# A change to a kernel

A Trainium2 kernel in raw Bass. Each change is traced through the code before it is run; then its result is given, and at the end why.

## The inputs

From the reference program:

~~~python
kernel_name = 'mk_hybrid_d1_jaxref_r8_52dbc0'
~~~

The reference program's inputs, by name, type and shape:

~~~text
L0_attn_a_x: float32 [4, 1024, 128]
L0_attn_a_Wq: float32 [128, 128]
L0_attn_a_Wk: float32 [128, 128]
L0_attn_a_Wv: float32 [128, 128]
L0_attn_a_Wo: float32 [128, 128]
L0_attn_b_ln_g: float32 [128]
L0_attn_b_ln_b: float32 [128]
L0_attn_b_W_in: float32 [128, 512]
L0_attn_b_conv_w: float32 [256, 4]
L0_attn_b_conv_b: float32 [256]
L0_attn_b_W_xp: float32 [256, 40]
L0_attn_b_W_dt: float32 [8, 256]
L0_attn_b_b_dt: float32 [256]
L0_attn_b_A_log: float32 [256, 16]
L0_attn_b_D_param: float32 [256]
L0_attn_b_W_out: float32 [256, 128]
L0_attn_b_res_scale: float32 [1]
L0_ffn_k0: bool [256, 512]
L0_ffn_k1: bool [512, 512]
L0_ffn_k2: bool [512, 128]
L0_ffn_s0: float32 []
L0_ffn_s1: float32 []
L0_ffn_s2: float32 []
~~~

## The kernel

This version passes the check below. Parts that the changes do not touch are left out, as marked.

~~~python
from contextlib import ExitStack
import numpy as np
import concourse.bass as bass
from concourse import mybir
F32 = mybir.dt.float32
BF16 = mybir.dt.bfloat16
F16 = mybir.dt.float16
U8 = mybir.dt.uint8
ALU = mybir.AluOpType
ACT = mybir.ActivationFunctionType
AX = mybir.AxisListType
NB, T, C, NH, HD = 4, 1024, 128, 16, 8
E2, NS, KC, RK = 2, 16, 4, 8
EPS = 1e-5
NEG = -1e30
CONST = {}
_at = 0
for _name, _n in (("ident", 128), ("e4", 128), ("e32", 32), ("hmask", 4), ("qmask", 4), ("idmod", 32), ("hsel", 128)):
    CONST[_name] = (_at, _n)
    _at += _n
NCONST = _at
NMASK = 3 * 512
def constants():
    out = np.zeros((128, NCONST + NMASK), np.float32)
    def put(name, a):
        at, n = CONST[name]
        out[: a.shape[0], at:at + n] = a.reshape(a.shape[0], n)
    p = np.arange(128)
    put("ident", np.eye(128, dtype=np.float32))
    q, k = np.arange(32)[:, None], np.arange(64)[None, :]
    win = np.where((k <= q + 32) & (k >= q + 1), 0.0, NEG)
    first = np.where((k <= q + 32) & (k >= q + 1) & (k >= 32), 0.0, NEG)
    r, c = np.arange(32)[:, None], np.arange(32)[None, :]
    stride = np.where((r // 16 == c // 16) & (c % 16 < r % 16), 0.0, NEG)
    head = np.concatenate([first] + [win] * 7, 1)
    rest = np.concatenate([win] * 8, 1)
    far = np.concatenate([stride] * 16, 1)
    out[:, NCONST:] = np.tile(np.concatenate([head, rest, far], 1), (4, 1))
    put("e4", (p[:, None] % 32 == p[None, :] % 32).astype(np.float32))
    put("e32", (p[:, None] % 32 == np.arange(32)[None, :]).astype(np.float32))
    put("hmask", (p[:, None] // 32 == np.arange(4)[None, :]).astype(np.float32))
    put("qmask", ((p[:, None] // 8 % 4 == np.arange(4)[None, :]) * float(HD) ** -0.5).astype(np.float32))
    put("idmod", (p[:96, None] % 32 == np.arange(32)[None, :]).astype(np.float32))
    put("hsel", (np.arange(16)[:, None] == p[None, :] // 8).astype(np.float32))
    return out
class Tok:
    def __init__(self, eng):
        self.eng, self.used, self.sem, self.value = eng, False, None, 0
def size(ap):
    n = 1
    for d in ap.shape[1:]:
        n *= d
    return n
class Costs:
    def __init__(self, name):
        self.name = name
    def plain(self, out, *_, **k):
        per, base = {"vector": (1.04, 60), "scalar": (0.84, 90), "gpsimd": (1.0, 100)}[self.name]
        return base + per * size(out)
    tensor_copy = tensor_scalar = scalar_tensor_tensor = tensor_tensor_scan = copy = activation = memset = bn_aggr = plain
    def bn_stats(self, out, in_):
        return self.plain(in_)
    def tensor_reduce(self, out, in_, *_):
        return self.plain(in_)
    def reciprocal(self, out, in_):
        return 60 + 6.3 * size(out)
    def tensor_tensor(self, out, a, b, op):
        if self.name == "gpsimd":
            return 100 + (169 if op == ALU.pow else 2.25) * size(out)
        return self.plain(out)
    def matmul(self, out, lhsT, rhs, **k):
        wide, load = max(64, size(rhs)) / 2.4, size(lhsT) / 1.2
        return 2 * max(2 * wide, load) if rhs.dtype == F32 else max(wide, load)
    def transpose(self, out, in_, ident):
        return 110
    def dma_start(self, *_, **k):
        return 2000
    def preload_act_table_set(self, *_):
        return 1300
class Queue:
    ENGINES = ("tensor", "vector", "scalar", "gpsimd", "sync")
    AFTER = {"tensor": 200, "vector": 80, "scalar": 120, "gpsimd": 100, "sync": 0}
    def __init__(self):
        self.streams, self.now = {}, None
        self.ops = {e: [] for e in self.ENGINES}
        self.costs = {e: Costs(e) for e in self.ENGINES}
    def stream(self, name):
        self.now = self.streams.setdefault(name, {e: [] for e in self.ENGINES})
    def add(self, eng, fn, waits, dma=False):
        tok = Tok(eng)
        tok.dma = dma
        flat, stack = [], [waits]
        while stack:
            w = stack.pop()
# ... lines 95 to 102 left out
        free = {e: 0.0 for e in self.ENGINES}
        done = {}
        at = {(s, e): 0 for s in self.streams for e in self.ENGINES}
# ... lines 106 to 131 left out
    def number(self, sem_of_engine, new_sem):
        for e, ops in self.ops.items():
            n = 0
            for _, _, tok in ops:
                if tok.dma:
                    tok.sem, tok.value = new_sem(), 16
                elif tok.used:
                    n += 1
                    tok.sem, tok.value = sem_of_engine[e], n
    def write(self, name, eng):
        seen = {}
        for waits, fn, tok in self.ops[name]:
# ... lines 144 to 153 left out
            if tok.dma:
                ins.then_inc(tok.sem, 16)
            elif tok.used:
                ins.then_inc(tok.sem, 1)
class Slots:
    def __init__(self, bufs):
        self.bufs, self.n, self.last, self.held = bufs, 0, [[] for _ in bufs], set()
    def take(self):
        i = self.n % len(self.bufs)
        self.n += 1
        assert i not in self.held
        self.held.add(i)
        w, self.last[i] = self.last[i], []
        return i, self.bufs[i], w
    def free(self, i, *toks):
        self.held.discard(i)
        self.last[i].extend(toks)
def hybrid_block(nc, ins, out):
    ctx = ExitStack()
    with ctx:
        def sb(name, shape, dt=F32):
            return ctx.enter_context(nc.sbuf_tensor(name, shape, dt))
# ... lines 176 to 178 left out
        q.stream("weights")
        def pe(fn, *w):
            return q.add("tensor", fn, w)
        def dv(fn, *w):
            return q.add("vector", fn, w)
        def ac(fn, *w):
            return q.add("scalar", fn, w)
        def po(fn, *w):
            return q.add("gpsimd", fn, w)
        def dma(fn, *w):
            return q.add("sync", fn, w, dma=True)
        banks = [ctx.enter_context(nc.psum_tensor(f"ps{i}", [128, 512], F32)) for i in range(8)]
        PA, PF, PM = Slots(banks[0:3]), Slots(banks[3:4]), Slots(banks[4:8])
        cst = sb("cst", [128, NCONST])
        def const(name, rows=128):
            at, n = CONST[name]
            return cst[0:rows, at:at + n]
        ident = const("ident")
        hmask = const("hmask")
        e32 = const("e32")
        masks = sb("masks", [128, 3, 512], BF16)
        e4 = sb("e4", [128, 128], BF16)
        idm = sb("idm", [96, 32], BF16)
        X = sb("X", [128, NB * 8, C])
        WT = sb("WT", [128, 4, 128])
        Win = sb("Win", [128, 512])
        Wk = sb("Wk", [128, KC, 256])
        Wxr = sb("Wxr", [128, 2, 40])
        Wx = sb("Wx", [128, 2, 104])
# ... lines 208 to 222 left out
        G = Slots([sb(f"g{i}", [128, 2, 512]) for i in range(4)])
        dA = Slots([sb(f"dA{i}", [128, 2, 512]) for i in range(2)])
        def flat(t):
            return t[:, :, :].rearrange("p a n -> p (a n)")
        mraw0, mraw1 = flat(G.bufs[0]), flat(G.bufs[1])
# ... lines 228 to 233 left out
        kt = flat(dA.bufs[1])[:, 0:512]
        def load(dst, src):
            def go(e):
                with nc.allow_non_contiguous_dma(reason="small vectors"):
                    return e.dma_start(dst, src)
            return dma(go)
        l_x = [None] * NB
        def load_x(b):
            l_x[b] = load(X[:, 8 * b:8 * b + 8, :], ins["x"][b].rearrange("(i p) c -> p i c", p=128))
        load_x(0)
        l_cst = load(cst[:, :], ins["consts"][:, 0:NCONST])
        l_m = [load(mraw0, ins["consts"][:, NCONST:NCONST + 1024]), load(mraw1[:, 0:512], ins["consts"][:, NCONST + 1024:])]
        l_w = [load(Wraw[:, i, :], ins[n]) for i, n in enumerate(("Wq", "Wk", "Wv", "Wo"))]
        l_s = [load(vec[:, 9 + i:10 + i], ins[f"s{i}"].to_broadcast((128, 1))) for i in range(3)]
        l_k0 = load(k0r, ins["k0"].rearrange("(a p) n -> p a n", p=128))
        l_k1 = load(k1r, ins["k1"].rearrange("(a p) n -> p a n", p=128))
        l_k2 = load(k2r, ins["k2"].rearrange("(a p) n -> p a n", p=128))
        l_win = load(Win[:, :], ins["W_in"])
        l_cw = load(cwr, ins["conv_w"].rearrange("(o e) k -> o (e k)", o=1).to_broadcast((128, 256 * KC)))
        l_wx = load(Wxr[:, :, :], ins["W_xp"].rearrange("(a p) n -> p a n", p=128))
        l_wdt = load(Wdt[96:104, :], ins["W_dt"])
        l_wo = load(Wout[:, :, :], ins["W_out"].rearrange("(a p) n -> p a n", p=128))
        l_al = load(Al[:, :, :], ins["A_log"].rearrange("(a p) n -> p a n", p=128))
# ... lines 257 to 260 left out
        for b in range(1, NB):
            load_x(b)
        mk_ = masks[:, :, :].rearrange("p a n -> p (a n)")
        c_mask = [dv(lambda e: e.tensor_copy(mk_[:, 0:1024], mraw0), l_m[0]), dv(lambda e: e.tensor_copy(mk_[:, 1024:1536], mraw1[:, 0:512]), l_m[1])]
        c_e4 = po(lambda e: e.tensor_scalar(e4[:, :], const("e4"), 1.0, None, ALU.mult), l_cst)
        c_sel = dv(lambda e: e.tensor_copy(idm[:, :], const("idmod", 96)), l_cst)
        c_expo = po(lambda e: e.memset(expo[:, :], -0.5))
        i, bank, w = PA.take()
        for j in range(4):
            t_w = pe(lambda e, j=j, bank=bank: e.transpose(bank[:, 128 * j:128 * j + 128], Wraw[:, j, :], ident), l_w[j], l_cst, w)
# ... lines 271 to 279 left out
        FS = fsc[:, 3:4]
# ... lines 281 to 286 left out
        c_w2 = dv(lambda e: e.tensor_scalar(w2[:, :, :].rearrange("p a n -> p (a n)"), kraw[:, 3072:3584],
                                            2.0, 1.0, ALU.mult, ALU.subtract), l_k2)
        cwv = cwr.rearrange("p (e k) -> p k e", k=KC)
        c_wk = dv(lambda e: e.tensor_tensor(Wk[:, :, :], cwv, Win[:, 0:256].unsqueeze(1).to_broadcast((128, KC, 256)), ALU.mult),
                  l_win, l_cw)
        G.free(0, c_mask)
        G.free(1, c_mask)
        G.free(2, c_wk)
        G.free(3, c_w0, c_w1, c_w2)
        dA.free(1, c_w0)
# ... lines 297 to 300 left out
        xready = [[l_x[b]] for b in range(NB)]
        small = {n: [Slots([sb(f"{n}{k}", [128] + d)]) for k, d in (("st", [8, 6]), ("mv", [8, 2]), ("rs", [2, 8]))]
                 for n in STAGES}
        LNA = Slots([sb("lna", [128, 8, C])])
        LNF = Slots([sb("lnf", [128, 4, C])])
        LNM = Slots([sb("lnm", [128, 8, C])])
        aT = sb("aT", [128, 32 + T])
        KT = sb("KT", [128, 32 + T])
        aP = sb("aP", [128, T])
        QT = sb("QT", [128, T])
        QM = Slots([sb(f"qm{i}", [128, 8, 4, 32]) for i in range(2)])
        V1 = Slots([sb("v1", [128, 4, 2, 4, 33])])
        V2 = Slots([sb("v2", [128, 4, 4, 4, 33])])
        Sx = Slots([sb(f"sx{i}", [128, 512]) for i in range(2)])
        PT = Slots([sb(f"pt{i}", [128, 4, 128]) for i in range(2)])
        mx = Slots([sb(f"mx{i}", [128, 16]) for i in range(4)])
        OM = Slots([sb(f"om{i}", [128, 16, 4, 32]) for i in range(1)])
        LM = Slots([sb(f"lm{i}", [128, 2, 16, 4, 4]) for i in range(1)])
        far = sb("far", [128, T])
        farc = sb("farc", [16, 2, T])
        near = Slots([sb(f"near{i}", [128, 256]) for i in range(1)])
        nearc = Slots([sb(f"nearc{i}", [16, 2, 256]) for i in range(1)])
        tmp = sb("tmp", [128, 2, 256])
        tmc = sb("tmc", [16, 4, 256])
        FA = Slots([sb(f"fa{i}", [128, 2, 512], F16) for i in range(1)])
# ... lines 326 to 332 left out
        BC = sb("BC", [96, T], BF16)
        hl = sb("hl", [128, 2, NS])
        z = [po(lambda e: e.memset(aT[:, 0:32], 0.0)), po(lambda e: e.memset(KT[:, 0:32], 0.0)),
             po(lambda e: e.memset(xnT[:, 0:4], 0.0)), po(lambda e: e.memset(hl[:, :, :], 0.0))]
        ones = []
        for v, n in ((V1.bufs[0], 2), (V2.bufs[0], 4)):
            zv = po(lambda e, v=v: e.memset(v[:, :, :, :, :], 0.0))
            r = 128 // n
            ones += [dv(lambda e, k=k, v=v, r=r: e.memset(v[r * k:r * k + r, :, k, :, 32], 1.0), zv) for k in range(n)]
        c_z = z + ones
        def norm(name, src, n, ready, dst, dwait):
            st, mv, rs = small[name]
            i1, s_, w1_ = st.take()
# ... lines 346 to 363 left out
        def attention(b):
            q.stream("attention")
            S = state
# ... lines 367 to 378 left out
            aPd = [po(lambda e, g=g: e.tensor_scalar(
                aP[:, 512 * g:512 * g + 512].rearrange("p (r j) -> p r j", j=16),
                aT[:, 32:32 + T].rearrange("p (j r) -> p r j", r=64)[:, 32 * g:32 * g + 32, :], 1.0, 0.0, ALU.mult, ALU.add),
                cp, S["attn_in"]) for g in range(2)]
            LNA.free(il, *tr)
            qk_done, q_done, k_done = [], [], []
            for h in range(2):
                i, bank, w = PA.take()
                t = pe(lambda e, h=h, bank=bank: e.matmul(bank[:, :], WT[:, 0, :], aT[:, 32 + 512 * h:544 + 512 * h], start=True, stop=True),
                       c_wt, cp, w)
# ... lines 389 to 391 left out
                PA.free(i, c)
                i, bank, w = PA.take()
                t = pe(lambda e, h=h, bank=bank: e.matmul(bank[:, :], WT[:, 1, :], aT[:, 32 + 512 * h:544 + 512 * h], start=True, stop=True), w)
                qk_done.append(t)
                c = ac(lambda e, h=h, bank=bank: e.copy(KT[:, 32 + 512 * h:544 + 512 * h], bank[:, :]), t, S["qk"], c_z)
                k_done.append(c)
                PA.free(i, c)
            aw = aT[:, :]
            def values(kind, g, cp=cp):
                i, bank, w = PA.take()
                iv, V, wv = (V1, V2)[kind].take()
                for k in range(4):
                    m = 4 * g + k
                    if kind:
                        t = pe(lambda e, k=k, m=m, bank=bank: e.matmul(
                            bank[:, 128 * k:128 * k + 128], aP[:, 128 * m:128 * m + 128], WT[:, 2, :], start=True, stop=True), aPd, w)
                        continue
                    for s in range(2):
                        t = pe(lambda e, k=k, m=m, s=s, bank=bank: e.matmul(
                            bank[64 * s:64 * s + 64, 128 * k:128 * k + 128],
                            aw[:, 64 * m + 32 * s:64 * m + 32 * s + 64], WT[:, 2, :], start=True, stop=True), cp, w)
                qk_done.append(t)
                r = (64, 32)[kind]
                vs = [ac(lambda e, s=s: e.copy(V[r * s:r * s + r, :, s, :, 0:32],
                                               bank[r * s:r * s + r, :].rearrange("p (k a d) -> p k a d", k=4, a=4)), t, wv, c_z)
                      for s in range(128 // r)]
                PA.free(i, *vs)
                return iv, V, vs
            Qs = QT[:, :].rearrange("p (j r) -> p r j", r=64)
            qmask = const("qmask")
            Ks = KT[:, 32:32 + T].rearrange("p (j r) -> p r j", r=64)
            s_last, farm, merged, atts, q_read = [], [], [], [], []
            for kind in (1, 0):
                nq, kw, nw = ((8, 64, 2), (16, 32, 4))[kind]
                for g in range((4, 2)[kind]):
                    io, om, wo_ = OM.take()
                    im, lm, wm_ = LM.take()
                    iv, V, v_done = values(kind, g)
                    qm, qm_done = [], []
                    for s in range(nq // 8):
                        iq, qt, wq = QM.take()
                        at = nq * g + 8 * s
                        qm.append((iq, qt))
                        for j in range(4):
# ... lines 436 to 438 left out
                            else:
                                src = QT[:, 32 * at:32 * at + 256].rearrange("p (a n) -> p a n", n=32)
                                dst = qt[:, :, j, :]
                            qm_done.append(po(lambda e, src=src, dst=dst, j=j: e.tensor_scalar(dst, src, qmask[:, j:j + 1], 0.0, ALU.mult, ALU.add),
                                              q_done, wq, l_cst))
                    q_read += qm_done
                    packed, tails, reads = [], [], []
                    for hg in range(4):
                        q.stream(f"heads{hg % 2}")
                        r0 = 32 * hg
                        i, bank, w = PA.take()
                        mk = 2 if kind else (0 if g == 0 else 1)
                        pe(lambda e, r0=r0, mk=mk, bank=bank: e.matmul(bank[:, :], e4[r0:r0 + 32, :], masks[r0:r0 + 32, mk, :], start=True,
                                                                      stop=False, skip_group_check=True), c_mask, c_e4, w)
                        for k in range(nq):
                            m = nq * g + k
                            lq = qm[k // 8][1][r0:r0 + 32, k % 8, :, :].rearrange("p a n -> p (a n)")
                            if kind == 0:
                                rk = KT[r0:r0 + 32, 32 * m:32 * m + 64]
                            else:
                                rk = Ks[r0:r0 + 32, 2 * m:2 * m + 2, :]
                            t = pe(lambda e, lq=lq, rk=rk, k=k, kw=kw, nq=nq, bank=bank: e.matmul(
                                bank[:, kw * k:kw * k + kw], lq, rk, start=False, stop=(k == nq - 1), skip_group_check=True), qm_done, k_done)
                        s_last.append(t)
                        reads.append(t)
                        ix, mm, wx_ = mx.take()
                        sv = bank[:, :].rearrange("p (a k) -> p a k", k=kw)
                        t = dv(lambda e, mm=mm, sv=sv, nq=nq: e.tensor_reduce(mm[:, 0:nq], sv, AX.X, ALU.max), t, wx_)
                        isx, sx, ws_ = Sx.take()
                        t2 = dv(lambda e, mm=mm, sv=sv, sx=sx, nq=nq, kw=kw: e.tensor_tensor(
                            sx[:, :].rearrange("p (a k) -> p a k", k=kw), sv, mm[:, 0:nq].unsqueeze(2).to_broadcast((128, nq, kw)),
                            ALU.subtract), t, ws_)
                        PA.free(i, t2)
                        pk = dv(lambda e, mm=mm, lm=lm, hg=hg, nq=nq: e.tensor_tensor(
                            lm[:, 1, 0:nq, hg, :], mm[:, 0:nq].unsqueeze(2).to_broadcast((128, nq, 4)),
                            hmask.unsqueeze(1).to_broadcast((128, nq, 4)), ALU.mult), t, wm_)
                        mx.free(ix, pk, t2)
                        packed.append(pk)
                        t3 = ac(lambda e, sx=sx: e.activation(sx[:, :], sx[:, :], ACT.Exp), t2)
                        i, bank, w = PA.take()
                        for k in range(4):
                            t4 = pe(lambda e, k=k, bank=bank, sx=sx: e.transpose(bank[:, 128 * k:128 * k + 128], sx[:, 128 * k:128 * k + 128], ident),
                                    t3, w)
                        Sx.free(isx, t4)
                        ip, pt, wp_ = PT.take()
                        t5 = ac(lambda e, pt=pt, bank=bank: e.copy(pt[:, :, :].rearrange("p a n -> p (a n)"), bank[:, :]), t4, wp_)
                        PA.free(i, t5)
                        per = (4, 2)[kind]
                        for o in range(4 // per):
                            i, bank, w = PA.take()
                            for k in range(per):
                                kk = per * o + k
                                t6 = pe(lambda e, k=k, kk=kk, bank=bank, pt=pt, g=g, hg=hg, nw=nw, V=V: e.matmul(
                                    bank[:, 33 * nw * k:33 * nw * (k + 1)], pt[:, kk, :], V[:, kk, :, hg, :], start=True, stop=True),
                                    t5, v_done, w)
                            ov = bank[:, 0:33 * nw * per].rearrange("p (a n) -> p a n", n=33)
                            a0, na = nw * per * o, nw * per
                            t7 = dv(lambda e, ov=ov, om=om, a0=a0, na=na, hg=hg: e.tensor_tensor(
                                om[:, a0:a0 + na, hg, :].rearrange("p a (h d) -> p a h d", h=4), ov[:, :, 0:32].rearrange("p a (h d) -> p a h d", h=4),
                                hmask.unsqueeze(1).unsqueeze(3).to_broadcast((128, na, 4, 8)), ALU.mult), t6, wo_)
                            t8 = dv(lambda e, ov=ov, lm=lm, a0=a0, na=na, hg=hg: e.tensor_tensor(
                                lm[:, 0, a0:a0 + na, hg, :], ov[:, :, 32:33].to_broadcast((128, na, 4)),
                                hmask.unsqueeze(1).to_broadcast((128, na, 4)), ALU.mult), t6, wm_)
                            PA.free(i, t7, t8)
                            packed += [t7, t8]
                        PT.free(ip, t6)
                        tails.append(t6)
                    q.stream("attention")
                    (V1, V2)[kind].free(iv, *tails)
                    for iq, _ in qm:
                        QM.free(iq, *reads)
                    done = []
                    for s in range(nq // 8):
                        i1, b1, wa = PA.take()
                        i2, b2, wb = PA.take()
                        for k in range(8):
                            a = 8 * s + k
                            t1 = pe(lambda e, k=k, a=a, b1=b1, om=om: e.matmul(
                                b1[:, 32 * k:32 * k + 32], om[:, a, :, :].rearrange("p a n -> p (a n)"), e32, start=True, stop=True), packed, wa)
                        for x in range(2):
                            for k in range(8):
                                a = 8 * s + k
                                t2 = pe(lambda e, k=k, a=a, x=x, b2=b2, lm=lm: e.matmul(
                                    b2[0:16, 256 * x + 32 * k:256 * x + 32 * k + 32], lm[:, x, a, :, :].rearrange("p a b -> p (a b)"),
                                    e32, start=True, stop=True), wb)
                        at = nq * g + 8 * s
                        if kind == 0:
                            olm = []
                            inr, nr, wn = near.take()
                            inc, nc_, wnc = nearc.take()
                            c1 = ac(lambda e, nr=nr, b1=b1: e.copy(nr[:, :], b1[:, 0:256]), t1, wn)
                            c2 = ac(lambda e, nc_=nc_, b2=b2: e.copy(nc_[:, :, :].rearrange("p a n -> p (a n)"), b2[0:16, :]), t2, wnc)
                            olm += [c1, c2]
                        else:
                            dst = far[:, :].rearrange("p (j r) -> p r j", r=64)[:, 2 * at:2 * at + 16, :]
                            v1 = b1[:, 0:256].rearrange("p (r j) -> p r j", j=16)
                            c1 = ac(lambda e, dst=dst, v1=v1: e.copy(dst, v1), t1, S["olm"])
                            dsc = farc[:, :, :].rearrange("p a (j r) -> p a r j", r=64)[:, :, 2 * at:2 * at + 16, :]
                            v2 = b2[0:16, :].rearrange("p (a r j) -> p a r j", a=2, j=16)
                            for x in range(2):
                                c2 = ac(lambda e, x=x, dsc=dsc, v2=v2: e.copy(dsc[:, x, :, :], v2[:, x, :, :]), t2, S["olm"])
                                farm.append(c2)
                            farm.append(c1)
                        PA.free(i1, c1)
                        PA.free(i2, c2)
                        done += [t1, t2]
                    OM.free(io, *done)
                    LM.free(im, *done)
                    if kind:
                        continue
                    cols = slice(256 * g, 256 * g + 256)
                    L1, M1 = nc_[:, 0, :], nc_[:, 1, :]
                    L2, M2 = farc[:, 0, cols], farc[:, 1, cols]
# ... lines 552 to 565 left out
                    ATT = tmp[:, 0, :]
# ... lines 567 to 580 left out
                    S["tmp"] = [t, f7]
            S["attn_in"] = qk_done + aPd
            S["qk"] = s_last + q_read
            S["olm"] = merged
            xready[b] = atts
        def ffn(b):
# ... lines 587 to 644 left out
        def mamba(b):
            q.stream("mamba")
            S = state
# ... lines 648 to 665 left out
            for h in range(2):
                for eb in range(2):
                    i, bank, w = PM.take()
                    t = pe(lambda e, h=h, eb=eb, bank=bank: e.matmul(bank[:, :], Win[:, 256 + 128 * eb:384 + 128 * eb],
                                                                    xnT[:, 4 + 512 * h:516 + 512 * h], start=True, stop=True), cp, l_win, w)
                    c = ac(lambda e, h=h, eb=eb, bank=bank: e.activation(zs[:, eb, 512 * h:512 * h + 512], bank[:, :], ACT.Silu), t, S["zs"])
                    PM.free(i, c)
                    zz.append(c)
# ... lines 674 to 729 left out
            for h in range(2):
# ... lines 731 to 733 left out
                Y = [held[0][1], held[1][1]]
                BB, CB = held[2][1], held[3][1]
# ... lines 736 to 789 left out
        def store(b):
            q.stream("ffn")
            outs.append(dma(lambda e: e.dma_start(out[b].rearrange("(i p) c -> p i c", p=128), X[:, 8 * b:8 * b + 8, :]), xready[b]))
# ... lines 793 to 802 left out
        sems = {e: ctx.enter_context(nc.semaphore(f"s_{e}")) for e in Queue.ENGINES}
        count = [0]
        def new_sem():
            count[0] += 1
            return ctx.enter_context(nc.semaphore(f"s_dma{count[0]}"))
# ... lines 808 to 810 left out
        def _(eng):
            q.write("sync", eng)
            for t in outs:
                eng.wait_ge(t.sem, 16)
        @block.tensor
        def _(eng):
            q.write("tensor", eng)
        @block.vector
        def _(eng):
            q.write("vector", eng)
        @block.scalar
        def _(eng):
            q.write("scalar", eng)
        @block.gpsimd
        def _(eng):
            q.write("gpsimd", eng)
STAGES = ("mamba", "attention", "ffn")
STREAMS = ("mamba", "attention", "heads0", "heads1", "ffn")
_INS = {"x": "L0_attn_a_x", "Wq": "L0_attn_a_Wq", "Wk": "L0_attn_a_Wk", "Wv": "L0_attn_a_Wv", "Wo": "L0_attn_a_Wo",
# ... lines 830 to 833 left out
def kernel(**inputs):
# ... lines 835 to 840 left out
    for short, name in _INS.items():
# ... lines 842 to 845 left out
        args[short] = nc.dram_tensor(f"in_{short}", a.shape, _mybir.dt.from_np(a.dtype), kind="ExternalInput").ap()
    c = constants()
    arrays["in_consts"] = c
    args["consts"] = nc.dram_tensor("in_consts", c.shape, _mybir.dt.from_np(c.dtype), kind="ExternalInput").ap()
    o = nc.dram_tensor("out_0", (NB, T, C), _mybir.dt.float32, kind="ExternalOutput").ap()
# ... lines 851 to 854 left out
~~~

## The check

Each version is built for the chip and then run in the instruction-level simulator with its race detector on. The run must end, and the outputs must be finite and agree with the reference within bounds. A version can fail by a data race, a semaphore race, a deadlock, NaN or inf, wrong values, a read of memory that it has not written, or a refusal by the build. The simulator fills memory that was never written with NaN and refuses most reads of bytes that still belong to an earlier tile.

## Change 1, to the kernel above

~~~diff
--- before.py
+++ after.py
@@ -15,7 +15,7 @@
 NEG = -1e30
 CONST = {}
 _at = 0
-for _name, _n in (("ident", 128), ("e4", 128), ("e32", 32), ("hmask", 4), ("qmask", 4), ("idmod", 32), ("hsel", 128)):
+for _name, _n in (("ident", 128), ("e32", 32), ("hmask", 4), ("dmask", 32), ("qmask", 4), ("idmod", 32), ("hsel", 128)):
     CONST[_name] = (_at, _n)
     _at += _n
 NCONST = _at
@@ -32,13 +32,13 @@
     first = np.where((k <= q + 32) & (k >= q + 1) & (k >= 32), 0.0, NEG)
     r, c = np.arange(32)[:, None], np.arange(32)[None, :]
     stride = np.where((r // 16 == c // 16) & (c % 16 < r % 16), 0.0, NEG)
-    head = np.concatenate([first] + [win] * 7, 1)
+    head = np.concatenate([first, win] * 4, 1)
     rest = np.concatenate([win] * 8, 1)
     far = np.concatenate([stride] * 16, 1)
     out[:, NCONST:] = np.tile(np.concatenate([head, rest, far], 1), (4, 1))
-    put("e4", (p[:, None] % 32 == p[None, :] % 32).astype(np.float32))
     put("e32", (p[:, None] % 32 == np.arange(32)[None, :]).astype(np.float32))
     put("hmask", (p[:, None] // 32 == np.arange(4)[None, :]).astype(np.float32))
+    put("dmask", (p[:, None] // 32 == np.arange(32)[None, :] // 8).astype(np.float32))
     put("qmask", ((p[:, None] // 8 % 4 == np.arange(4)[None, :]) * float(HD) ** -0.5).astype(np.float32))
     put("idmod", (p[:96, None] % 32 == np.arange(32)[None, :]).astype(np.float32))
     put("hsel", (np.arange(16)[:, None] == p[None, :] // 8).astype(np.float32))
@@ -195,13 +195,14 @@
             return cst[0:rows, at:at + n]
         ident = const("ident")
         hmask = const("hmask")
+        dmask = const("dmask")
         e32 = const("e32")
         masks = sb("masks", [128, 3, 512], BF16)
         e4 = sb("e4", [128, 128], BF16)
         idm = sb("idm", [96, 32], BF16)
         X = sb("X", [128, NB * 8, C])
         WT = sb("WT", [128, 4, 128])
-        Win = sb("Win", [128, 512])
+        Win = sb("Win", [128, 256])
         Wk = sb("Wk", [128, KC, 256])
         Wxr = sb("Wxr", [128, 2, 40])
         Wx = sb("Wx", [128, 2, 104])
@@ -248,7 +249,8 @@
         l_k0 = load(k0r, ins["k0"].rearrange("(a p) n -> p a n", p=128))
         l_k1 = load(k1r, ins["k1"].rearrange("(a p) n -> p a n", p=128))
         l_k2 = load(k2r, ins["k2"].rearrange("(a p) n -> p a n", p=128))
-        l_win = load(Win[:, :], ins["W_in"])
+        l_wu = load(mraw1[:, 512:768], ins["W_in"][:, 0:256])
+        l_win = load(Win[:, :], ins["W_in"][:, 256:512])
         l_cw = load(cwr, ins["conv_w"].rearrange("(o e) k -> o (e k)", o=1).to_broadcast((128, 256 * KC)))
         l_wx = load(Wxr[:, :, :], ins["W_xp"].rearrange("(a p) n -> p a n", p=128))
         l_wdt = load(Wdt[96:104, :], ins["W_dt"])
@@ -262,7 +264,7 @@
             load_x(b)
         mk_ = masks[:, :, :].rearrange("p a n -> p (a n)")
         c_mask = [dv(lambda e: e.tensor_copy(mk_[:, 0:1024], mraw0), l_m[0]), dv(lambda e: e.tensor_copy(mk_[:, 1024:1536], mraw1[:, 0:512]), l_m[1])]
-        c_e4 = po(lambda e: e.tensor_scalar(e4[:, :], const("e4"), 1.0, None, ALU.mult), l_cst)
+        c_e4 = [dv(lambda e, k=k: e.tensor_copy(e4[:, 32 * k:32 * k + 32], ident[:, 0:32]), l_cst) for k in range(4)]
         c_sel = dv(lambda e: e.tensor_copy(idm[:, :], const("idmod", 96)), l_cst)
         c_expo = po(lambda e: e.memset(expo[:, :], -0.5))
         i, bank, w = PA.take()
@@ -287,10 +289,10 @@
         c_w2 = dv(lambda e: e.tensor_scalar(w2[:, :, :].rearrange("p a n -> p (a n)"), kraw[:, 3072:3584],
                                             2.0, 1.0, ALU.mult, ALU.subtract), l_k2)
         cwv = cwr.rearrange("p (e k) -> p k e", k=KC)
-        c_wk = dv(lambda e: e.tensor_tensor(Wk[:, :, :], cwv, Win[:, 0:256].unsqueeze(1).to_broadcast((128, KC, 256)), ALU.mult),
-                  l_win, l_cw)
+        c_wk = dv(lambda e: e.tensor_tensor(Wk[:, :, :], cwv, mraw1[:, 512:768].unsqueeze(1).to_broadcast((128, KC, 256)), ALU.mult),
+                  l_wu, l_cw)
         G.free(0, c_mask)
-        G.free(1, c_mask)
+        G.free(1, c_mask, c_wk)
         G.free(2, c_wk)
         G.free(3, c_w0, c_w1, c_w2)
         dA.free(1, c_w0)
@@ -302,11 +304,11 @@
         small = {n: [Slots([sb(f"{n}{k}", [128] + d)]) for k, d in (("st", [8, 6]), ("mv", [8, 2]), ("rs", [2, 8]))]
                  for n in STAGES}
         LNA = Slots([sb("lna", [128, 8, C])])
+        aP = flat(LNA.bufs[0])
         LNF = Slots([sb("lnf", [128, 4, C])])
         LNM = Slots([sb("lnm", [128, 8, C])])
         aT = sb("aT", [128, 32 + T])
-        KT = sb("KT", [128, 32 + T])
-        aP = sb("aP", [128, T])
+        KD = sb("KD", [128, 4, 32 + T])
         QT = sb("QT", [128, T])
         QM = Slots([sb(f"qm{i}", [128, 8, 4, 32]) for i in range(2)])
         V1 = Slots([sb("v1", [128, 4, 2, 4, 33])])
@@ -314,8 +316,8 @@
         Sx = Slots([sb(f"sx{i}", [128, 512]) for i in range(2)])
         PT = Slots([sb(f"pt{i}", [128, 4, 128]) for i in range(2)])
         mx = Slots([sb(f"mx{i}", [128, 16]) for i in range(4)])
-        OM = Slots([sb(f"om{i}", [128, 16, 4, 32]) for i in range(1)])
-        LM = Slots([sb(f"lm{i}", [128, 2, 16, 4, 4]) for i in range(1)])
+        OM = Slots([sb(f"om{i}", [128, 4, 4, 32]) for i in range(2)])
+        LM = Slots([sb(f"lm{i}", [128, 2, 4, 4, 4]) for i in range(2)])
         far = sb("far", [128, T])
         farc = sb("farc", [16, 2, T])
         near = Slots([sb(f"near{i}", [128, 256]) for i in range(1)])
@@ -332,7 +334,7 @@
         dtu = sb("dtu", [128, 2, T])
         BC = sb("BC", [96, T], BF16)
         hl = sb("hl", [128, 2, NS])
-        z = [po(lambda e: e.memset(aT[:, 0:32], 0.0)), po(lambda e: e.memset(KT[:, 0:32], 0.0)),
+        z = [po(lambda e: e.memset(aT[:, 0:32], 0.0)), po(lambda e: e.memset(KD[:, :, :], 0.0)),
              po(lambda e: e.memset(xnT[:, 0:4], 0.0)), po(lambda e: e.memset(hl[:, :, :], 0.0))]
         ones = []
         for v, n in ((V1.bufs[0], 2), (V2.bufs[0], 4)):
@@ -379,8 +381,7 @@
             aPd = [po(lambda e, g=g: e.tensor_scalar(
                 aP[:, 512 * g:512 * g + 512].rearrange("p (r j) -> p r j", j=16),
                 aT[:, 32:32 + T].rearrange("p (j r) -> p r j", r=64)[:, 32 * g:32 * g + 32, :], 1.0, 0.0, ALU.mult, ALU.add),
-                cp, S["attn_in"]) for g in range(2)]
-            LNA.free(il, *tr)
+                cp, tr) for g in range(2)]
             qk_done, q_done, k_done = [], [], []
             for h in range(2):
                 i, bank, w = PA.take()
@@ -393,9 +394,10 @@
                 i, bank, w = PA.take()
                 t = pe(lambda e, h=h, bank=bank: e.matmul(bank[:, :], WT[:, 1, :], aT[:, 32 + 512 * h:544 + 512 * h], start=True, stop=True), w)
                 qk_done.append(t)
-                c = ac(lambda e, h=h, bank=bank: e.copy(KT[:, 32 + 512 * h:544 + 512 * h], bank[:, :]), t, S["qk"], c_z)
-                k_done.append(c)
-                PA.free(i, c)
+                cs = [ac(lambda e, h=h, a=a, bank=bank: e.copy(KD[32 * a:32 * a + 32, a, 32 + 512 * h:544 + 512 * h], bank[32 * a:32 * a + 32, :]),
+                         t, S["qk"], c_z) for a in range(4)]
+                k_done += cs
+                PA.free(i, *cs)
             aw = aT[:, :]
             def values(kind, g, cp=cp):
                 i, bank, w = PA.take()
@@ -419,13 +421,11 @@
                 return iv, V, vs
             Qs = QT[:, :].rearrange("p (j r) -> p r j", r=64)
             qmask = const("qmask")
-            Ks = KT[:, 32:32 + T].rearrange("p (j r) -> p r j", r=64)
+            Ks = KD[:, :, 32:32 + T].rearrange("p a (j r) -> p a r j", r=64)
             s_last, farm, merged, atts, q_read = [], [], [], [], []
             for kind in (1, 0):
-                nq, kw, nw = ((8, 64, 2), (16, 32, 4))[kind]
+                nq, kw, nw, per = ((8, 64, 2, 2), (16, 32, 4, 1))[kind]
                 for g in range((4, 2)[kind]):
-                    io, om, wo_ = OM.take()
-                    im, lm, wm_ = LM.take()
                     iv, V, v_done = values(kind, g)
                     qm, qm_done = [], []
                     for s in range(nq // 8):
@@ -442,108 +442,108 @@
                             qm_done.append(po(lambda e, src=src, dst=dst, j=j: e.tensor_scalar(dst, src, qmask[:, j:j + 1], 0.0, ALU.mult, ALU.add),
                                               q_done, wq, l_cst))
                     q_read += qm_done
-                    packed, tails, reads = [], [], []
-                    for hg in range(4):
-                        q.stream(f"heads{hg % 2}")
-                        r0 = 32 * hg
-                        i, bank, w = PA.take()
-                        mk = 2 if kind else (0 if g == 0 else 1)
-                        pe(lambda e, r0=r0, mk=mk, bank=bank: e.matmul(bank[:, :], e4[r0:r0 + 32, :], masks[r0:r0 + 32, mk, :], start=True,
-                                                                      stop=False, skip_group_check=True), c_mask, c_e4, w)
-                        for k in range(nq):
-                            m = nq * g + k
-                            lq = qm[k // 8][1][r0:r0 + 32, k % 8, :, :].rearrange("p a n -> p (a n)")
-                            if kind == 0:
-                                rk = KT[r0:r0 + 32, 32 * m:32 * m + 64]
-                            else:
-                                rk = Ks[r0:r0 + 32, 2 * m:2 * m + 2, :]
-                            t = pe(lambda e, lq=lq, rk=rk, k=k, kw=kw, nq=nq, bank=bank: e.matmul(
-                                bank[:, kw * k:kw * k + kw], lq, rk, start=False, stop=(k == nq - 1), skip_group_check=True), qm_done, k_done)
-                        s_last.append(t)
-                        reads.append(t)
-                        ix, mm, wx_ = mx.take()
-                        sv = bank[:, :].rearrange("p (a k) -> p a k", k=kw)
-                        t = dv(lambda e, mm=mm, sv=sv, nq=nq: e.tensor_reduce(mm[:, 0:nq], sv, AX.X, ALU.max), t, wx_)
-                        isx, sx, ws_ = Sx.take()
-                        t2 = dv(lambda e, mm=mm, sv=sv, sx=sx, nq=nq, kw=kw: e.tensor_tensor(
-                            sx[:, :].rearrange("p (a k) -> p a k", k=kw), sv, mm[:, 0:nq].unsqueeze(2).to_broadcast((128, nq, kw)),
-                            ALU.subtract), t, ws_)
-                        PA.free(i, t2)
-                        pk = dv(lambda e, mm=mm, lm=lm, hg=hg, nq=nq: e.tensor_tensor(
-                            lm[:, 1, 0:nq, hg, :], mm[:, 0:nq].unsqueeze(2).to_broadcast((128, nq, 4)),
-                            hmask.unsqueeze(1).to_broadcast((128, nq, 4)), ALU.mult), t, wm_)
-                        mx.free(ix, pk, t2)
-                        packed.append(pk)
-                        t3 = ac(lambda e, sx=sx: e.activation(sx[:, :], sx[:, :], ACT.Exp), t2)
+                    if kind == 0:
+                        inr, nr, wn = near.take()
+                        inc, nc_, wnc = nearc.take()
+                        olm = []
+                    tails, reads = [], []
+                    for u in range(4 // per):
+                        io, om, wo_ = OM.take()
+                        im, lm, wm_ = LM.take()
+                        packed = []
+                        for kk in range(per * u, per * u + per):
+                            q.stream(f"heads{kk % 2}")
+                            i, bank, w = PA.take()
+                            mk = 2 if kind else (0 if g == kk == 0 else 1)
+                            pe(lambda e, mk=mk, bank=bank: e.matmul(bank[:, :], e4[:, :], masks[:, mk, :], start=True,
+                                                                   stop=False, skip_group_check=True), c_mask, c_e4, w)
+                            bw = bank[:, :].rearrange("p (a w k) -> p a w k", a=4, w=nw)
+                            for k in range(nw):
+                                wi = nw * kk + k
+                                m = nq * g + wi
+                                lq = qm[wi // 8][1][:, wi % 8, :, :].rearrange("p a n -> p (a n)")
+                                if kind == 0:
+                                    rk, dst = KD[:, :, 32 * m:32 * m + 64], bw[:, :, k, :]
+                                else:
+                                    rk, dst = Ks[:, :, 2 * m:2 * m + 2, :], bw[:, :, k, :].rearrange("p a (r j) -> p a r j", r=2)
+                                t = pe(lambda e, lq=lq, rk=rk, dst=dst, k=k, nw=nw: e.matmul(
+                                    dst, lq, rk, start=False, stop=(k == nw - 1), skip_group_check=True), qm_done, k_done)
+                            s_last.append(t)
+                            reads.append(t)
+                            na = 4 * nw
+                            ix, mm, wx_ = mx.take()
+                            sv = bank[:, :].rearrange("p (a k) -> p a k", k=kw)
+                            t = dv(lambda e, mm=mm, sv=sv, na=na: e.tensor_reduce(mm[:, 0:na], sv, AX.X, ALU.max), t, wx_)
+                            isx, sx, ws_ = Sx.take()
+                            t2 = dv(lambda e, mm=mm, sv=sv, sx=sx, na=na, kw=kw: e.tensor_tensor(
+                                sx[:, :].rearrange("p (a k) -> p a k", k=kw), sv, mm[:, 0:na].unsqueeze(2).to_broadcast((128, na, kw)),
+                                ALU.subtract), t, ws_)
+                            PA.free(i, t2)
+                            t3 = ac(lambda e, sx=sx: e.activation(sx[:, :], sx[:, :], ACT.Exp), t2)
+                            w0_ = nw * (kk - per * u)
+                            pk = dv(lambda e, mm=mm, lm=lm, na=na, nw=nw, w0_=w0_: e.tensor_tensor(
+                                lm[:, 1, w0_:w0_ + nw, :, :], mm[:, 0:na].rearrange("p (a w) -> p w a", w=nw).unsqueeze(3).to_broadcast((128, nw, 4, 4)),
+                                hmask.unsqueeze(1).unsqueeze(1).to_broadcast((128, nw, 4, 4)), ALU.mult), t, wm_)
+                            mx.free(ix, pk, t2)
+                            packed.append(pk)
+                            i, bank, w = PA.take()
+                            for k in range(4):
+                                t4 = pe(lambda e, k=k, bank=bank, sx=sx: e.transpose(bank[:, 128 * k:128 * k + 128], sx[:, 128 * k:128 * k + 128], ident),
+                                        t3, w)
+                            Sx.free(isx, t4)
+                            ip, pt, wp_ = PT.take()
+                            t5 = ac(lambda e, pt=pt, bank=bank: e.copy(pt[:, :, :].rearrange("p a n -> p (a n)"), bank[:, :]), t4, wp_)
+                            PA.free(i, t5)
+                            ng = 8 // nw
+                            for o in range(4 // ng):
+                                i, bank, w = PA.take()
+                                bo = bank[:, 0:264].rearrange("p (w a n) -> p w a n", w=nw, a=ng)
+                                for k in range(ng):
+                                    a = ng * o + k
+                                    t6 = pe(lambda e, k=k, a=a, bo=bo, pt=pt, V=V, kk=kk: e.matmul(
+                                        bo[:, :, k, :], pt[:, a, :], V[:, kk, :, a, :], start=True, stop=True), t5, v_done, w)
+                                ws, gs = slice(w0_, w0_ + nw), slice(ng * o, ng * o + ng)
+                                t7 = dv(lambda e, bo=bo, om=om, ws=ws, gs=gs, nw=nw, ng=ng: e.tensor_tensor(
+                                    om[:, ws, gs, :], bo[:, :, :, 0:32], dmask.unsqueeze(1).unsqueeze(1).to_broadcast((128, nw, ng, 32)),
+                                    ALU.mult), t6, wo_)
+                                t8 = dv(lambda e, bo=bo, lm=lm, ws=ws, gs=gs, nw=nw, ng=ng: e.tensor_tensor(
+                                    lm[:, 0, ws, gs, :], bo[:, :, :, 32:33].to_broadcast((128, nw, ng, 4)),
+                                    hmask.unsqueeze(1).unsqueeze(1).to_broadcast((128, nw, ng, 4)), ALU.mult), t6, wm_)
+                                PA.free(i, t7, t8)
+                                packed += [t7, t8]
+                            PT.free(ip, t6)
+                            tails.append(t6)
                         i, bank, w = PA.take()
                         for k in range(4):
-                            t4 = pe(lambda e, k=k, bank=bank, sx=sx: e.transpose(bank[:, 128 * k:128 * k + 128], sx[:, 128 * k:128 * k + 128], ident),
-                                    t3, w)
-                        Sx.free(isx, t4)
-                        ip, pt, wp_ = PT.take()
-                        t5 = ac(lambda e, pt=pt, bank=bank: e.copy(pt[:, :, :].rearrange("p a n -> p (a n)"), bank[:, :]), t4, wp_)
-                        PA.free(i, t5)
-                        per = (4, 2)[kind]
-                        for o in range(4 // per):
-                            i, bank, w = PA.take()
-                            for k in range(per):
-                                kk = per * o + k
-                                t6 = pe(lambda e, k=k, kk=kk, bank=bank, pt=pt, g=g, hg=hg, nw=nw, V=V: e.matmul(
-                                    bank[:, 33 * nw * k:33 * nw * (k + 1)], pt[:, kk, :], V[:, kk, :, hg, :], start=True, stop=True),
-                                    t5, v_done, w)
-                            ov = bank[:, 0:33 * nw * per].rearrange("p (a n) -> p a n", n=33)
-                            a0, na = nw * per * o, nw * per
-                            t7 = dv(lambda e, ov=ov, om=om, a0=a0, na=na, hg=hg: e.tensor_tensor(
-                                om[:, a0:a0 + na, hg, :].rearrange("p a (h d) -> p a h d", h=4), ov[:, :, 0:32].rearrange("p a (h d) -> p a h d", h=4),
-                                hmask.unsqueeze(1).unsqueeze(3).to_broadcast((128, na, 4, 8)), ALU.mult), t6, wo_)
-                            t8 = dv(lambda e, ov=ov, lm=lm, a0=a0, na=na, hg=hg: e.tensor_tensor(
-                                lm[:, 0, a0:a0 + na, hg, :], ov[:, :, 32:33].to_broadcast((128, na, 4)),
-                                hmask.unsqueeze(1).to_broadcast((128, na, 4)), ALU.mult), t6, wm_)
-                            PA.free(i, t7, t8)
-                            packed += [t7, t8]
-                        PT.free(ip, t6)
-                        tails.append(t6)
+                            t1 = pe(lambda e, k=k, om=om, bank=bank: e.matmul(
+                                bank[:, 32 * k:32 * k + 32], om[:, k, :, :].rearrange("p a n -> p (a n)"), e32, start=True, stop=True), packed, w)
+                        for x in range(2):
+                            for k in range(4):
+                                t2 = pe(lambda e, k=k, x=x, lm=lm, bank=bank: e.matmul(
+                                    bank[0:16, 128 + 128 * x + 32 * k:160 + 128 * x + 32 * k], lm[:, x, k, :, :].rearrange("p a b -> p (a b)"),
+                                    e32, start=True, stop=True))
+                        OM.free(io, t1)
+                        LM.free(im, t2)
+                        if kind == 0:
+                            c1 = ac(lambda e, nr=nr, bank=bank, u=u: e.copy(nr[:, 128 * u:128 * u + 128], bank[:, 0:128]), t2, wn)
+                            c2 = ac(lambda e, nc_=nc_, bank=bank, u=u: e.copy(nc_[:, :, 128 * u:128 * u + 128],
+                                                                             bank[0:16, 128:384].rearrange("p (a n) -> p a n", a=2)), t2, wnc)
+                            olm += [c1, c2]
+                            PA.free(i, c1, c2)
+                        else:
+                            at = 2 * (nq * g + 4 * u)
+                            dst = far[:, :].rearrange("p (j r) -> p r j", r=64)[:, at:at + 8, :]
+                            v1 = bank[:, 0:128].rearrange("p (r j) -> p r j", j=16)
+                            c1 = ac(lambda e, dst=dst, v1=v1: e.copy(dst, v1), t2, S["olm"])
+                            dsc = farc[:, :, :].rearrange("p a (j r) -> p a r j", r=64)[:, :, at:at + 8, :]
+                            v2 = bank[0:16, 128:384].rearrange("p (a r j) -> p a r j", a=2, j=16)
+                            c2 = ac(lambda e, dsc=dsc, v2=v2: e.copy(dsc, v2), t2, S["olm"])
+                            farm += [c1, c2]
+                            PA.free(i, c1, c2)
                     q.stream("attention")
                     (V1, V2)[kind].free(iv, *tails)
                     for iq, _ in qm:
                         QM.free(iq, *reads)
-                    done = []
-                    for s in range(nq // 8):
-                        i1, b1, wa = PA.take()
-                        i2, b2, wb = PA.take()
-                        for k in range(8):
-                            a = 8 * s + k
-                            t1 = pe(lambda e, k=k, a=a, b1=b1, om=om: e.matmul(
-                                b1[:, 32 * k:32 * k + 32], om[:, a, :, :].rearrange("p a n -> p (a n)"), e32, start=True, stop=True), packed, wa)
-                        for x in range(2):
-                            for k in range(8):
-                                a = 8 * s + k
-                                t2 = pe(lambda e, k=k, a=a, x=x, b2=b2, lm=lm: e.matmul(
-                                    b2[0:16, 256 * x + 32 * k:256 * x + 32 * k + 32], lm[:, x, a, :, :].rearrange("p a b -> p (a b)"),
-                                    e32, start=True, stop=True), wb)
-                        at = nq * g + 8 * s
-                        if kind == 0:
-                            olm = []
-                            inr, nr, wn = near.take()
-                            inc, nc_, wnc = nearc.take()
-                            c1 = ac(lambda e, nr=nr, b1=b1: e.copy(nr[:, :], b1[:, 0:256]), t1, wn)
-                            c2 = ac(lambda e, nc_=nc_, b2=b2: e.copy(nc_[:, :, :].rearrange("p a n -> p (a n)"), b2[0:16, :]), t2, wnc)
-                            olm += [c1, c2]
-                        else:
-                            dst = far[:, :].rearrange("p (j r) -> p r j", r=64)[:, 2 * at:2 * at + 16, :]
-                            v1 = b1[:, 0:256].rearrange("p (r j) -> p r j", j=16)
-                            c1 = ac(lambda e, dst=dst, v1=v1: e.copy(dst, v1), t1, S["olm"])
-                            dsc = farc[:, :, :].rearrange("p a (j r) -> p a r j", r=64)[:, :, 2 * at:2 * at + 16, :]
-                            v2 = b2[0:16, :].rearrange("p (a r j) -> p a r j", a=2, j=16)
-                            for x in range(2):
-                                c2 = ac(lambda e, x=x, dsc=dsc, v2=v2: e.copy(dsc[:, x, :, :], v2[:, x, :, :]), t2, S["olm"])
-                                farm.append(c2)
-                            farm.append(c1)
-                        PA.free(i1, c1)
-                        PA.free(i2, c2)
-                        done += [t1, t2]
-                    OM.free(io, *done)
-                    LM.free(im, *done)
                     if kind:
                         continue
                     cols = slice(256 * g, 256 * g + 256)
@@ -580,6 +580,7 @@
                     atts.append(x1)
                     S["tmp"] = [t, f7]
             S["attn_in"] = qk_done + aPd
+            LNA.free(il, *qk_done)
             S["qk"] = s_last + q_read
             S["olm"] = merged
             xready[b] = atts
@@ -666,7 +667,7 @@
             for h in range(2):
                 for eb in range(2):
                     i, bank, w = PM.take()
-                    t = pe(lambda e, h=h, eb=eb, bank=bank: e.matmul(bank[:, :], Win[:, 256 + 128 * eb:384 + 128 * eb],
+                    t = pe(lambda e, h=h, eb=eb, bank=bank: e.matmul(bank[:, :], Win[:, 128 * eb:128 + 128 * eb],
                                                                     xnT[:, 4 + 512 * h:516 + 512 * h], start=True, stop=True), cp, l_win, w)
                     c = ac(lambda e, h=h, eb=eb, bank=bank: e.activation(zs[:, eb, 512 * h:512 * h + 512], bank[:, :], ACT.Silu), t, S["zs"])
                     PM.free(i, c)
~~~

### Trace

1. The diff in order.
- `CONST`: `e4` goes, `dmask` (32) is added, `NCONST` moves.
- `constants`: the `head` mask becomes `[first, win] * 4`; `dmask` is filled.
- `Win` shrinks to 256 columns; `l_wu` loads the left half of `W_in` into `mraw1[:, 512:768]`; `c_wk` reads it there; `G.free(1, ...)` gains `c_wk`.
- `c_e4` becomes four vector copies of `ident[:, 0:32]`.
- `aP` becomes a view of `LNA`; `LNA.free` moves to the end of `attention`.
- `KT` becomes `KD`, [128, 4, 1056], zeroed and filled by blocks.
- `OM` and `LM` shrink to 4 windows with 2 buffers each.
- The head loop becomes a loop over `u` and `kk`; the combine step moves inside it.
- Mamba's `Win` index loses its 256 offset.

2. Constants. The offsets become ident 0, e32 128, hmask 160, dmask 164, qmask 196, idmod 200, hsel 232, so `NCONST` = 360. `put` and `const` use the same table, and the mask loads start at `NCONST`. `dmask` lies in `cst`, written by `l_cst`. Is its vector read ordered after that load? `c_e4` and `c_sel` wait for `l_cst` on the same engine earlier, so yes.

3. `e4`. Contraction now covers 128 partitions while the masks are tiled four times; would the mask be added four times? `ident[:, 0:32]` is nonzero only in rows 0..31, so `e4[p, 32k+c]` is 1 only at p = c < 32. Output row m gets `masks[m % 32, n]` once; the rest add 0 × -1e30 = 0. `c_e4` is a list, and the wait flattening uses a stack over nested waits, as `c_mask` already requires.

4. `Win`. `mraw1` is 1024 wide; masks use 0:512 and the new load 512:768. Lines 228 to 233 are left out, so another alias in that half cannot be excluded by sight; the old `G.free(1, c_mask)` names only the mask copies as readers of that buffer. `c_wk` waits for `l_wu, l_cw`, and the buffer's next user waits for `c_wk`. Mamba reads `Win[:, 0:128]` and `[128:256]`, formerly 256:384 and 384:512: the same weights, with `l_win`.

5. `aP` over `LNA`. 8 × 128 = 1024 columns, so the size agrees. Writes by `aPd` wait for `cp, tr`, and `tr` are the transposes formerly given to `LNA.free`, that is, the readers of the normalized rows. Who protects `aP` from the next batch's norm? `LNA.free(il, *qk_done)`, where `values` appends the last matmul of each call, including the two that read `aP`. The Trainium skill, on the TensorE page, states that matmuls start and complete in program order, so the last one covers the earlier ones. Dropping `S["attn_in"]` from `aPd` removes only the old `aP` WAR, now carried by the slot. For `aT`, `cp`'s wait is in a left-out line; `attn_in` still contains `qk_done + aPd`.

6. `KD`. The memset on gpsimd covers all four blocks. Each copy writes `KD[32a:32a+32, a, ...]` from PSUM partitions 32a, after `t, S["qk"], c_z`. Score matmuls also read the zero blocks; are they ordered after the memset? They wait for `k_done`, whose copies waited for `c_z`. The next batch's copies wait for `S["qk"]`, which holds `s_last`. Nothing unwritten remains: columns 0:32 are zero too.

7. Scores. The new tuple gives kind 0: nq 8, kw 64, nw 2, per 2; kind 1: 16, 32, 4, 1. Kind 0, g=0, kk=0, k=0: `rk` = [128, 4, 64], `dst` = `bw[:, :, 0, :]` = [128, 4, 64], `lq` = [128, 128]. Row 32j+n, block a sums only channels 32a..32a+31 masked to j: head 4a+j. Last trip g=3, kk=3, k=1: m=31, columns 992:1056, in range. Kind 1 last: m=31, `Ks[:, :, 62:64, :]`, in range, [128, 4, 2, 16] against `dst` of the same shape. Mask columns (a, w, k): for g=kk=0 `[first, win]` repeats per a, so only window 0 gets `first`. Right. The mask matmul covers the whole bank with `start=True`; the rest accumulate, in the same stream.

8. Softmax and values. `na` = 8 or 16, within `mx` of 16. The transposed chunk a holds (w, k) rows, matching `V[:, kk, :, a, :]`, whose row blocks are 64 or 32 for each window. `bo`: 2·4·33 = 4·2·33 = 264. Each matmul writes [128, nw, 33] in its own columns; a later `start=True` clears bits, not data, per the Trainium skill's PSUM page, and none accumulates. `t7` and `t8` have one PSUM input and three free dims, like the old `t7`. `pk` reads `mm` as (w, a) with its wait on the reduce `t`; `t` is not rebound before it.

9. Coverage of `om` and `lm`. Kind 0, u=1: kk=2 gives w0_=0, kk=3 gives w0_=2, so four windows are filled. Kind 1: w0_=0, nw=4; o=0,1 fill gs 0:2 and 2:4. `packed` holds all the pk, t7, t8. `dmask` keeps columns 8j..8j+7 for rows of j, equal to the old hmask product.

10. Combine. `t1` waits for `packed, w`; the `t2` matmuls have no wait. Can they start early? They follow in the same stream on the same engine. Columns: t1 0:128, t2 128:256 and 256:384. `OM.free(io, t1)` and `LM.free(im, t2)` use the last readers. Both copies wait for t2, so neither reads the bank while PE writes it.

11. Destinations. Kind 1: at = 2·(16g+4u), last 2·28 = 56, slice 56:64 of 64. `dsc` and `v2` are [16, 2, 8, 16]; three free dims on ScalarE already occur in the `vs` copy. Kind 0: u=0,1 fill `nr` 0:128, 128:256. `near` is taken once per g; its free is in left-out lines, using names that still exist (`inr`, `inc`, `olm`).

12. Slots. PA is freed before each next take inside an iteration; QM takes 1 or 2 of 2; OM and LM take one at a time. Every wait names an operation traced earlier, so trace order is one valid order; the merge is left out.

13. Space per partition: KD +12672, aP -4096, Win -1024, OM -4096, LM -1024, cst -384: about +2048 bytes. The total cannot be formed.

14. No fault found. The riskiest access is `aPd` writing into `LNA`, closed by `cp, tr` before and `LNA.free(il, *qk_done)` after. The remaining doubts are the 2 KiB growth and the unseen aliases. A pass is expected.

Verdict before the run: it passes the check (chance of passing: 83 in 100).

### Result

The version passed the check.

## Why change 1 passed

A near version failed with a data race:

~~~text
PsumBankConflict: PSUM bank conflict (core 0): Activation READ(ps0) and the earlier PE WRITE(ps0) both use PSUM bank 0, partitions 0-31, and nothing orders them: the earlier instruction is PE instruction #48 and engine Activation is only synchronized with PE instructions through #40.
Prior Instruction I-169 :  PE Matmult out=[dt.float32@ps0_set+352:[[512, 16], [1, 32]]] in=[dt.float32@cst_set+128:[[360, 128], [1, 32]], dt.float32@lm0_set+112:[[128, 128], [1, 16]]] start_tensor_calc=True stop_tensor_calc=True tile_size=(128, 32) tile_position=(0, 0)  update:S[s_tensor]++1
[cut]
~~~

From that version to this one:

~~~diff
--- before.py
+++ after.py
@@ -526,5 +526,5 @@
                         LM.free(im, t2)
                         if kind == 0:
-                            c1 = ac(lambda e, nr=nr, bank=bank, u=u: e.copy(nr[:, 128 * u:128 * u + 128], bank[:, 0:128]), t1, wn)
+                            c1 = ac(lambda e, nr=nr, bank=bank, u=u: e.copy(nr[:, 128 * u:128 * u + 128], bank[:, 0:128]), t2, wn)
                             c2 = ac(lambda e, nc_=nc_, bank=bank, u=u: e.copy(nc_[:, :, 128 * u:128 * u + 128],
                                                                              bank[0:16, 128:384].rearrange("p (a n) -> p a n", a=2)), t2, wnc)
@@ -535,5 +535,5 @@
                             dst = far[:, :].rearrange("p (j r) -> p r j", r=64)[:, at:at + 8, :]
                             v1 = bank[:, 0:128].rearrange("p (r j) -> p r j", j=16)
-                            c1 = ac(lambda e, dst=dst, v1=v1: e.copy(dst, v1), t1, S["olm"])
+                            c1 = ac(lambda e, dst=dst, v1=v1: e.copy(dst, v1), t2, S["olm"])
                             dsc = farc[:, :, :].rearrange("p a (j r) -> p a r j", r=64)[:, :, at:at + 8, :]
                             v2 = bank[0:16, 128:384].rearrange("p (a r j) -> p a r j", a=2, j=16)
~~~

The riskiest place is the new combine step, where both results now share one PSUM bank. The `t1` matmuls fill columns 0:128. The eight `t2` matmuls then write columns 128:384 of partitions 0 to 15 in the same bank. The evacuating copies `c1` and `c2` both wait for `t2`. That is the last PE write to the bank, and matmuls complete in program order (the Trainium skill's TensorE page), so no write remains in flight.

The near version made `c1` wait for `t1` only. Its columns were finished, but PE could still be writing other columns of the bank, since nothing ordered those writes before the read. The message names PE instruction #48, writing at `ps0_set+352` from `lm0_set+112`. Column 352 is 128 + 128·1 + 32·3 and offset 112 is 64·1 + 16·3, so this is the `t2` matmul with x=1, k=3, the last of the eight. Activation was synchronized only through #40, eight earlier, which fits `t1`. The reader is likely `c1`, since `c2` already waited for `t2`; the first in code order is the kind 1 copy into `far`.

The rule comes from the message and the PSUM page: two engines conflict on bank and quadrant, even at disjoint columns. In the old kernel `t1` wrote `b1` and `t2` wrote `b2`, separate banks, so waiting for `t1` was enough.

On a chip. No chip run of this version is shown, and a pass in the simulator leaves that open.

The trace in hindsight. The forecast was right. Step 10 decided it: it set out the shared columns 0:128, 128:256 and 256:384 and noted that both copies wait for `t2`. That is exactly the line the near version lacks, though step 14 named the `aP` view as the riskiest access instead. The recount agrees: `NCONST` 360, `bo` 264 columns, last far slice 56:64, and growth of 12672 − 4096 − 1024 − 4096 − 1024 − 384 = 2048 bytes. Steps 4, 5, 11, 12 and 13 leaned on left-out lines: the raw-weight aliases, the meaning of `tr`, the frees of `near`, the merge and the space total. The simulator pass settles these for the check.

To carry over. When a change packs results of two matmul groups that had separate banks into one PSUM bank and quadrant, check that every evacuating copy is ordered against all the matmuls into that bank and quadrant (it waits for the last of them, or the later ones wait for the copy), not just against the group whose columns it reads.
